# A change to a kernel

A Trainium2 kernel in raw Bass. Each change is traced through the code before it is run; then its result is given, and at the end why.

## The inputs

From the reference program:

~~~python
kernel_name = 'mk_conv_attn_hybrid_d2_conv_nchw128_r2_bd0cf8'
~~~

The reference program's inputs, by name, type and shape:

~~~text
x: float32 [16, 64, 56, 56]
L0_conv_w2: float32 [64, 64, 1, 3]
L0_conv_p6w: float32 [1, 64, 7, 1]
L0_conv_w7: float32 [64, 1, 1, 5]
L0_conv_w8: float32 [64, 1, 5, 5]
L0_conv_p9w: float32 [1, 1, 7, 64]
L1_attn_mask: bool [4, 2048]
L1_attn_wq_w: float32 [1024, 64]
L1_attn_wq_b: float32 [1024]
L1_attn_wk_w: float32 [1024, 64]
L1_attn_wk_b: float32 [1024]
L1_attn_wv_w: float32 [1024, 64]
L1_attn_wv_b: float32 [1024]
L1_attn_dense_w: float32 [64, 1024]
L1_attn_dense_b: float32 [64]
L1_ffn_gate_w: float32 [32, 64]
L1_ffn_gate_b: float32 [32]
L1_ffn_weight1: float32 [32, 65, 256]
L1_ffn_weight2: float32 [32, 257, 64]
~~~

## The kernel

This version passes the check below. Parts that the changes do not touch are left out, as marked.

~~~python
import math
import concourse.bass as bass
from concourse import mybir
from contextlib import ExitStack
F32, F16, BF16 = mybir.dt.float32, mybir.dt.float16, mybir.dt.bfloat16
ALU = mybir.AluOpType
ACT = mybir.ActivationFunctionType
AX = mybir.AxisListType
P = 128
IMAGES, C, H, W = 16, 64, 56, 56
S = H * W
PAIRS = IMAGES // 2
HEADS = 16
FEAT = HEADS * C
NCHUNK = FEAT // P
ROWS = 8
PIX = ROWS * W
NPIX = S // PIX
TILES = (S + P - 1) // P
LAST = S - (TILES - 1) * P
GROUP = 2 * PIX // P
GROUPS = [(g, min(GROUP, TILES - g)) for g in range(0, TILES, GROUP)]
NG = len(GROUPS)
SUB = PIX // 4
COLGROUP = 8
STEPS = 2 * NPIX
EXPERTS, HIDDEN = 32, 256
PADH, PITCH = H + 8, W + 6
GSIZE = 4 + PADH * PITCH + 8
PADH2, PADW2 = H + 6, W + 4
SPLIT = PITCH // 2
COLS = SPLIT + 6
HALFP = 2 * H
COLGROUPS = [(g, min(COLGROUP, COLS - g)) for g in range(0, COLS, COLGROUP)]
STRIP = 32
TURN = STRIP // 2
STRIPS = P // STRIP
KTILES = 2 * TILES
TAPS = [(8, k) for k in range(25)] + [(7, k) for k in (0, 1, 3, 4)]
POOL_UNITS = 3
POOL_PIECES = 25 * POOL_UNITS
DVE_PIECES = 25 * (NG - POOL_UNITS)
PIECES = DVE_PIECES + (len(TAPS) - 25) * NG
YT_TILES = [None, None, 0, 1]
SUM_TILES = [None, None, 1, 5]
STD_TILES = [None, None, 6, 10]
SCALE_TILES = [None, None, 8, 12]
SPLIT_TILES = [None, 0, 9, 13]
UTS_TILES = [None, 2, 12, 18]
DIAGONALS = 8
HALVES = (slice(0, C), slice(C, P))
CORR_SCALE = -1.0 / math.sqrt(S * 7 * C)
FIRST_TAPS = TAPS[:25 - DIAGONALS] + TAPS[25:]
FIRST_PIECES = len(FIRST_TAPS) * NG
STATS_TILE, MEAN_TILE, CENTRE_TILE, VAR_TILE, SPREAD_TILE, NORM_TILE = 3, 13, 13, 15, 16, 18
K_PIECES, FRONT_PIECES, Q_PIECES, DRAIN_PIECES = 1, PIECES, (1, 0, 0, 1), 1
PRODUCT_TILE, PRODUCT_SLOT, POOL_LAG = 20, 3, 4
TILE_PRODUCTS = KTILES - PRODUCT_TILE
SLOTS = 4 * STEPS
DEN_LAG, SUM_LAG, RECIP_LAG, COPY_LAG, RB_LAG, OUT_LAG, PARTS_LAG = 4, 5, 5, 9, 10, 11, 15
FOLD_SLOTS = {8 * n + (22 if n < NPIX - 2 else 20): n for n in range(NPIX)}
FRONT_SLOTS = {SLOTS + s: g for g, s in enumerate((1, 3, 5, 7))}
LN2_SLOTS = {31: 0, 47: 1, 61: 2, 69: 3}
ALL_SLOTS = 70
HIDING = 9
LN_EPS, GN_EPS, DEN_EPS = 1e-5, 1e-5, 1e-5
CONV_PARTS = [((2 * g * ROWS, (2 * g + 1) * ROWS), ROWS) for g in range(NG - 1)]
CONV_PARTS += [((H - ROWS, H - ROWS // 2), ROWS // 2)]
def slot_of_step(j, lag):
    return j >= lag and (j - lag) % 4 == 0 and (j - lag) // 4 < STEPS
def tile_rows(t):
    return LAST if t == TILES - 1 else P
class Signal:
    def __init__(self, sem, per_pair, setup=0, unit=1):
        self.sem, self.per, self.setup, self.unit = sem, per_pair, setup, unit
    def first(self, n):
        return self.sem, n * self.unit
    def at(self, pair, n):
        return self.sem, pair * (self.per * self.unit) + (self.setup + n) * self.unit
    def after(self, n):
        return self.sem, (self.setup + PAIRS * self.per + n) * self.unit
def program(nc, x, w2, p6w, w7, w8, p9w, wq_w, wq_b, wk_w, wk_b, wv_w, wv_b, dense_w, dense_b,
            gate_w, gate_b, weight1, weight2, ident_c, avg_c, cst_c, cs_c,
            out, t_keep, w_keep, o_keep, r_keep):
    ctx = ExitStack()
    with ctx:
        ctx.enter_context(nc.allow_non_contiguous_dma(reason="small weights"))
        def sb(name, shape, dtype=F32):
            return ctx.enter_context(nc.sbuf_tensor(name, shape, dtype))
        def signal(name, per_pair=0, setup=0, unit=1):
            return Signal(ctx.enter_context(nc.semaphore(name)), per_pair, setup, unit)
        arena = sb("arena", [P, S + GSIZE + PADH2 * PADW2])
        X = arena[:, 0:S]
        G = arena[:, S:S + GSIZE]
        def g_window(row, col, rows):
            at = 4 + row * PITCH + col
            return G[:, at:at + rows * PITCH].rearrange("p (h w) -> p h w", w=PITCH)[:, :, 0:W]
        T2 = arena[:, S + GSIZE:].rearrange("p (h w) -> p h w", w=PADW2)
        QSIZE = NCHUNK * PIX
        region = sb("region", [P, COLS * P + 2 * S])
        Q = [region[:, i * QSIZE:(i + 1) * QSIZE].rearrange("p (c n) -> p c n", n=PIX) for i in range(3)]
        UCOL = region[:, 0:COLS * P].rearrange("p (j c) -> p j c", c=P)
        un1 = region[:, 0:TILES * P]
        E = region[:, QSIZE:QSIZE + 2 * FEAT].rearrange("p (b f) -> p b f", b=2)
        AT = [region[:, QSIZE + (2 + i) * FEAT:QSIZE + (3 + i) * FEAT] for i in range(2)]
        KT = region[:, QSIZE + 4 * FEAT:QSIZE + 7 * FEAT].rearrange("p (b f) -> p b f", b=3)
        LG = region[0:C, COLS * P:COLS * P + S]
        WT = region[:, COLS * P:COLS * P + TILES * C].rearrange("p (t e) -> p t e", e=C)
        EW = region[0:C, COLS * P + S:COLS * P + 2 * S]
        Y = sb("Y", [P, S])
        un2 = sb("un2", [P, TILES * P])
        UN = {1: un1.rearrange("p (g c) -> p g c", c=C),
              2: un2[:, :].rearrange("p (g c) -> p g c", c=C)}
        UT = {1: un1.rearrange("p (t c) -> p t c", c=P), 2: un2[:, :].rearrange("p (t c) -> p t c", c=P)}
        SQ = sb("SQ", [P, 2 * GROUP, C])
        UHL = sb("UHL", [P, 2 * TILES, 2, C], F16)
        plane = sb("plane", [P, S])
        UTS = [plane[:, i * S // 2:(i + 1) * S // 2].bitcast(F16) for i in range(2)]
        U2 = plane[:, :]
        small = sb("small", [P, S])
        MW = [small[:, i * FEAT:(1 + i) * FEAT].rearrange("p (c o) -> p c o", o=P) for i in range(2)]
        KK = [small[:, 2 * FEAT + i * NCHUNK * STRIP:2 * FEAT + (i + 1) * NCHUNK * STRIP]
# ... lines 123 to 125 left out
        PRODUCT = [uhl.bitcast(F32)[:, i * 2 * PIX:(i + 1) * 2 * PIX] for i in range(3)]
        EQ = sb("EQ", [P, 2, 2, PIX])
        WKH, WKL, WQH, WQL = (sb(n, [P, FEAT], F16) for n in ("WKH", "WKL", "WQH", "WQL"))
        BD = sb("BD", [P, HEADS, P + 2])
# ... lines 130 to 133 left out
        RB = sb("RB", [P, 4, 2 * PIX])
        CST = sb("CST", [P, S])
        CS = sb("CS", [P, TILES, 2])
        IDN = sb("IDN", [P, P])
        IDH = sb("IDH", [P, P], F16)
        AVG = sb("AVG", [P, P])
        SEL = sb("SEL", [P, STRIP])
        FOLD = sb("FOLD", [P, C])
        GWT = sb("GWT", [P, C])
        BOTH = sb("BOTH", [P, C])
        UA = sb("UA", [P, 3, 2, C])
        DS = sb("DS", [P, PIX])
        OS = sb("OS", [P, 2, PIX])
        RR = sb("RR", [P, 2, SUB])
        PT = sb("PT", [C + 1, EXPERTS + 1, IMAGES])
        P6 = sb("P6", [P, 7])
        W8C = sb("W8C", [P, 25])
        W7C = sb("W7C", [P, 5])
        DBC = sb("DBC", [P, 1])
        GBC = sb("GBC", [C, 1])
        NEG1 = sb("NEG1", [P, 1])
        NEGH = sb("NEGH", [P, 1])
        BS = sb("BS", [P, NPIX, 6])
        MV = sb("MV", [P, 8])
        ST = sb("ST", [P, 2, 4, 2 * GROUP])
        MX = sb("MX", [C, 12])
        ps = {a: ctx.enter_context(nc.psum_tensor(f"ps_{a}", [P, 512 * (2 if a in "ABC" else 1)], F32))
              for a in "ABCDE"}
        turn = [0]
        def misc():
            turn[0] += 1
            return "ABC"[turn[0] % 3]
        def front_uses(first=0):
            return [(("t2", g), misc()) for g in range(first, NG)]
        def correlation_uses():
            return [(("ucol", g), misc()) for g in range(len(COLGROUPS))] + [("t3", "D")]
        def back_uses(routing):
            uses = [("t3t", "C"), (("conv", 0), "A"), (("conv", 1), "B"), (("yt", 0), "C"), (("conv", 2), "A"),
                    (("yt", 1), "B")]
            uses += [(("wt", 0), "C"), (("wt", 1), "B"), ("pool", "E")] if routing else []
            uses += [(("conv", 3), "C")] + ([("pool_turned", "E")] if routing else [])
            return uses + [(("uts", 0, 0), "D"), (("uts", 1, 0), "E")]
        def pair_uses(last):
            uses = []
            for k in range(KTILES):
                uses += [(("kp", k), "AB"[k % 2])]
                uses += [(("yt", YT_TILES.index(k)), "C")] if k in YT_TILES else []
                uses += [(("kv", 0, 0), "C")] if k == 2 else []
                if k in UTS_TILES:
                    uses += [(("uts", i, UTS_TILES.index(k)), "DE"[i]) for i in range(2)]
                uses += [("gmean", "E")] if k == MEAN_TILE and not last else []
                uses += [("gvar", "D")] if k == VAR_TILE and not last else []
                uses += [(("kv", 1, 0), "D"), (("kv", 1, 1), "E")] if k == TILES else []
            uses += [(("m", i, g), misc()) for i in range(2) for g in range(2)]
            for j in range(ALL_SLOTS):
                uses += [(("qp", *divmod(j, 4)), "AB"[j % 2])] if j < SLOTS else []
                uses += [(("fold", FOLD_SLOTS[j]), "E")] if j in FOLD_SLOTS else []
                uses += [(("yt2", LN2_SLOTS[j]), "BA"[j % 2])] if j in LN2_SLOTS else []
                uses += [(("rb", *divmod(j - COPY_LAG, 4)), "C")] if 0 <= j - COPY_LAG < SLOTS else []
                uses += [(("dsum", (j - SUM_LAG) // 4), "E")] if slot_of_step(j, SUM_LAG) else []
                uses += [(("den", (j - 2) // 4), "E")] if slot_of_step(j, 2) else []
                uses += [(("t2", FRONT_SLOTS[j]), "AB"[FRONT_SLOTS[j] % 2])] if j in FRONT_SLOTS and not last else []
                uses += [(("out", (j - OUT_LAG) // 4), "D")] if slot_of_step(j, OUT_LAG) else []
            uses += [] if last else correlation_uses()
            uses += [(("u2", g), misc()) for g in range(NG)]
            uses += [(("lg", g), misc()) for g in range(NG)]
            return uses + ([(("wt", g), misc()) for g in range(2)] + [("pool", "D"), ("pool_turned", "E")] if last
                           else back_uses(True))
        final_uses = [(("hid", 0), "A"), (("hid", 1), "B"), (("turn", 0), "C"), (("turn", 1), "A"), ("eo", "B")]
        final_uses += [(("add", q, n), "ABC"[(q * NPIX + n) % 3]) for q in range(PAIRS) for n in range(NPIX)]
        spans = {
            "setup": [(k, misc()) for k in ("wk", "wq", "wd", "vd", "w2", "gw")]
            + [("gmean", misc()), ("gvar", misc())] + front_uses() + correlation_uses() + back_uses(False),
            "loop": pair_uses(False), "last": pair_uses(True), "final": final_uses}
        order, base = {}, {}
        count = dict.fromkeys("ABCDE", 0)
        for span, uses in spans.items():
            base[span] = dict(count)
            for key, a in uses:
                count[a] += 1
                order[span, key] = (a, count[a] - base[span][a])
            if span == "loop":
                per_pair = {a: count[a] - base[span][a] for a in "ABCDE"}
                count = {a: base[span][a] + (PAIRS - 1) * per_pair[a] for a in "ABCDE"}
        filled_s = {a: signal(f"ps_{a}_filled") for a in "ABCDE"}
        emptied_s = {a: signal(f"ps_{a}_emptied") for a in "ABCDE"}
        spare = {a: int(a in "DE") for a in "ABCDE"}
        class Here:
            def __init__(self, span, pair=0):
                self.span, self.pair = span, pair
            def value(self, a, n):
                if self.span == "loop":
                    return self.pair * per_pair[a] + (base["loop"][a] + n)
                return base[self.span][a] + n
            def area(self, key):
                return ps[order[self.span, key][0]]
            def room(self, key):
                a, n = order[self.span, key]
                return emptied_s[a].sem, self.value(a, n - 1 + spare[a])
            def filled(self, key):
                a, n = order[self.span, key]
                return filled_s[a].sem, self.value(a, n)
            def emptied(self, key):
                a, n = order[self.span, key]
                return emptied_s[a].sem, self.value(a, n + spare[a])
            def all_emptied(self, keys):
                return list({order[self.span, k][0]: self.emptied(k) for k in keys}.values())
            def all_before(self, which="ABC"):
                return [(emptied_s[a].sem, self.value(a, spare[a])) for a in which]
            def fill(self, key):
                return filled_s[order[self.span, key][0]].sem, 1
            def empty(self, key):
                return emptied_s[order[self.span, key][0]].sem, 1
        def products_done(k, here):
            if k % TILES == TILES - 1:
                return here.filled(("kv", k // TILES, k // TILES))
            return kv_used.at(here.pair, k + 1 - k // TILES)
# ... lines 251 to 275 left out
        eq_ready = signal("eq_ready", 4 * STEPS)
# ... lines 277 to 296 left out
        WNAT = {n: v[:, 0:NCHUNK * P].rearrange("p (c s d) -> p c s d", s=2, d=C)
                for n, v in (("k", un2), ("q", region), ("v", plane))}
        WB = {n: v[:, NCHUNK * P:NCHUNK * P + NCHUNK] for n, v in (("k", un2), ("q", region), ("v", plane))}
        DN = Y[0:C, 0:FEAT]
        W2N = Y[:, FEAT:FEAT + 3 * C].rearrange("p (i k) -> p i k", k=3)
        W2B = Y[:, 1216:1216 + 3 * P].rearrange("p (k s i) -> p k s i", k=3, s=2)
        GWB = Y[0:C, 1600:1600 + P]
        P9N = Y[:, 1728:1728 + 7 * C].rearrange("p (k b) -> p k b", k=7)
        DIAG = region[:, COLS * P:COLS * P + DIAGONALS * C].rearrange("p (k c) -> p k c", c=C)
        WDT = Y[:, 2304:2304 + NCHUNK * C].rearrange("p (c o) -> p c o", o=C)
# ... lines 307 to 311 left out
        FOURS = EXPERTS // STRIPS
        HROWS = RB[:, :, :].rearrange("p b n -> p (b n)")[:, 0:FOURS * HIDDEN]
        HID = bd[:, 0:2 * FOURS * P].rearrange("p (g a b) -> p g a b", a=2, b=P)
        ONES = bd[0:1, 2 * FOURS * P:2 * FOURS * P + STRIP]
        EO = arena[:, 3 * S:3 * S + FOURS * C]
        OD = EQ[:, :, :, :].rearrange("p b c n -> p (b c n)")[:, 0:PAIRS * P].rearrange("p (q o) -> p q o", o=P)
        LAST_ORDER = [PAIRS - 1] + list(range(PAIRS - 1))
        lower, upper = slice(0, C), slice(C, P)
        ew = slice(COLS * P + S, COLS * P + 2 * S)
        rb = RB[:, :, :].rearrange("p b n -> p (b n)")
        LT = [Y[:, :], CST[:, :], small[:, 0:S], uhl.bitcast(F32)[:, 0:S], un2[:, 0:S], arena[:, S:2 * S],
              rb[:, 0:S], region[:, 0:S]]
        LW = [EW, region[upper, ew], plane[upper, :], plane[lower, :], arena[lower, 0:S],
              arena[upper, 2 * S:3 * S], arena[upper, 0:S], arena[lower, 2 * S:3 * S]]
        LFULL = [region[:, ew], region[:, ew], plane[:, :], plane[:, :], arena[:, 0:S],
                 arena[:, 2 * S:3 * S], arena[:, 0:S], arena[:, 2 * S:3 * S]]
        LDUE = [[1], [1], [2, 3], [3], [4, 6], [5, 7], [6], [7]]
        block = ctx.enter_context(nc.Block())
        @block.sync
        def _(sp):
# ... lines 332 to 354 left out
            def pair_of_images(here):
# ... lines 356 to 362 left out
                for s in range(STEPS):
# ... lines 364 to 368 left out
                    for h in range(2):
                        if s >= 1:
                            sp.wait_ge(*here.filled(("rb", s - 1, 2 * h + 1)))
                        for i in range(2):
                            at = HEADS * (s % 2) + NCHUNK * i + 4 * h
                            sp.dma_start(RB[HALVES[i], 2 * h:2 * h + 2, :].rearrange("p b n -> p (b n)"),
                                         bass.AP(r_keep.tensor, r_keep.offset + at * PIX,
                                                 [[0, C], [1, 4 * PIX]]))\
                                .then_inc(spread_loaded[h].sem, 16)
                sp.wait_ge(*here.emptied(("fold", NPIX - 1)))
                if here.span == "loop":
                    sp.dma_start(t_keep[bass.ds(pair * P, P), :], Y[:, :]).then_inc(t_stored.sem, 16)
# ... lines 381 to 386 left out
            def load_t(k):
                q = LAST_ORDER[k]
                sp.dma_start(LT[k], t_keep[q * P:(q + 1) * P, :]).then_inc(last_t[k - 1].sem, 16)
            def load_w(k):
                q = LAST_ORDER[k]
                sp.dma_start(LW[k], w_keep[q * C:(q + 1) * C, :]).then_inc(last_w[k - 1].sem, 16)
# ... lines 393 to 405 left out
            load_t(3)
            sp.wait_ge(*Here("last").emptied("pool_turned"))
            sp.dma_start(B2S, weight2[:, HIDDEN:HIDDEN + 1, :].rearrange("e a o -> a e o"))\
                .then_inc(w2_loaded.sem, 16)
            load_t(4)
            sp.wait_ge(*end.emptied(("hid", 1)))
            load_w(4)
            load_t(5)
            load_w(5)
            sp.wait_ge(*end.emptied("eo"))
            for j in range(STRIPS):
                sp.dma_start(o_keep.rearrange("i (g j) o -> j i g o", j=STRIPS)[j],
# ... lines 418 to 438 left out
        def _(pool):
# ... lines 440 to 452 left out
            def deviations(sums, std, pair, g, turn):
                pool.wait_ge(*sums.at(pair, g + 1))
                pool.tensor_scalar(ST[:, g % 2, 2, :], ST[:, g % 2, 1, :], 1.0 / C, LN_EPS, ALU.mult, ALU.add)\
                    .then_inc(variance.sem, 1)
                pool.wait_ge(*turn)
                pool.tensor_tensor(out=ST[:, g % 2, 3, :], in0=ST[:, g % 2, 2, :], op=ALU.pow,
                                   in1=NEGH[:, 0:1].broadcast_to([P, 2 * GROUP])).then_inc(std.sem, 1)
            def group_norm(here):
                pool.wait_ge(*here.emptied("gvar"))
                pool.tensor_tensor(out=MV[:, 7:8], in0=MV[:, 6:7], in1=NEGH[:, 0:1], op=ALU.pow)\
                    .then_inc(gn_scale.sem, 1)
            def pair_of_images(here):
                pair = here.pair
                def tap_sum(m):
                    cut = slice(m % POOL_UNITS * 2 * PIX, (m % POOL_UNITS + 1) * 2 * PIX)
                    if m >= POOL_UNITS:
                        pool.wait_ge(*pool_taps.at(pair + 1, m - POOL_UNITS + 1))
                    pool.wait_ge(*product_ready.at(pair + 1, m + 1))
                    pool.tensor_tensor(out=X[:, cut], in0=X[:, cut], in1=PRODUCT[m % 3],
                                       op=ALU.add).then_inc(pool_taps.sem, 1)
                for k in range(KTILES):
                    i, t = divmod(k, TILES)
                    if i == 0 and t % GROUP == 0:
                        pool.wait_ge(*un1_ready.at(pair, t // GROUP + 1))
# ... lines 477 to 503 left out
            pair_of_images(Here("last", PAIRS - 1))
            pool.wait_ge(*Here("last").emptied("pool_turned"))
            pool.memset(OD, 0.0).then_inc(od_zeroed.sem, 1)
        @block.scalar
        def _(act):
            act.wait_ge(*zeroed.first(1))
            act.wait_ge(*loaded.first(1))
            def front(here, groups):
                for g in groups:
                    key, (parts, rows) = ("t2", g), CONV_PARTS[g]
                    act.wait_ge(*here.filled(key))
                    for b, row in enumerate(parts):
                        for i in range(2):
                            src = here.area(key)[HALVES[i ^ b], i * 512:i * 512 + rows * W]
                            ins = act.activation(T2[HALVES[i], 3 + row:3 + row + rows, 2:2 + W],
                                                 src.rearrange("p (h w) -> p h w", w=W), ACT.Copy)
                    ins.then_inc(*here.empty(key))
            def tokens(here, which, g):
                key, (t, m) = ({1: "yt", 2: "yt2"}[which], g), GROUPS[g]
                act.wait_ge(*here.filled(key))
                src = here.area(key)[:, 0:m * P].rearrange("p (t c) -> p t c", c=P)
                full = m if g < NG - 1 else m - 1
                ins = act.activation(UT[which][:, t:t + full, :], src[:, 0:full], ACT.Copy)
                if full < m:
                    ins = act.activation(UT[which][0:LAST, t + full, :], src[0:LAST, full], ACT.Copy)
                ins.then_inc(*here.empty(key))
            def high_part(pair, g):
                t, m = GROUPS[g]
                act.wait_ge(*un1_ready.at(pair, g + 1))
                act.activation(UHL[:, 2 * t:2 * t + 2 * m, 0, :], UN[1][:, 2 * t:2 * t + 2 * m, :], ACT.Copy)\
                    .then_inc(u_high.sem, 1)
            def split_tokens(here, g):
                for i in range(2):
                    key, (t, m) = ("uts", i, g), GROUPS[g]
                    n = min(S - t * P, m * P)
                    act.wait_ge(*here.filled(key))
                    act.activation(UTS[i][:, t * P:t * P + n], here.area(key)[:, 0:512].bitcast(F16)[:, 0:n],
                                   ACT.Copy).then_inc(*here.empty(key))
            def routing_weights(here):
                for g in range(2):
                    key, m = ("wt", g), (16 if g == 0 else TILES - 16)
                    act.wait_ge(*here.filled(key))
                    src = here.area(key)[:, 0:m * C].rearrange("p (t e) -> p t e", e=C)
                    full = m if g == 0 else m - 1
                    ins = act.activation(WT[:, 16 * g:16 * g + full, :], src[:, 0:full], ACT.Copy)
                    if full < m:
                        ins = act.activation(WT[0:LAST, 16 * g + full, :], src[0:LAST, full], ACT.Copy)
                    ins.then_inc(*here.empty(key))
            def pool_sums(here):
                act.wait_ge(*here.filled("pool"))
                act.activation(OS[:, 1, 0:P], here.area("pool")[:, 0:P], ACT.Copy).then_inc(*here.empty("pool"))
            def pooled(here):
                act.wait_ge(*here.filled("pool_turned"))
                for i in range(2):
                    ins = act.activation(
                        PT[0:C, 0:EXPERTS, bass.ds(2 * here.pair + i, 1)].rearrange("p e a -> p (e a)"),
                        here.area("pool_turned")[0:C, i * EXPERTS:(i + 1) * EXPERTS], ACT.Copy)
                ins.then_inc(*here.empty("pool_turned"))
            def columns(here):
                for g, (j, m) in enumerate(COLGROUPS):
                    key = ("ucol", g)
                    act.wait_ge(*here.filled(key))
                    act.activation(UCOL[0:HALFP, j:j + m, :],
                                   here.area(key)[0:HALFP, 0:m * P].rearrange("p (j c) -> p j c", c=P),
                                   ACT.Copy).then_inc(*here.empty(key))
# ... lines 569 to 582 left out
            def shares(here):
                act.wait_ge(*lmax_ready.at(here.pair, 1))
                act.activation(EW, LG, ACT.Exp, bias=MX[:, 8:9], accum_out=MX[:, 9:10])\
                    .then_inc(exp_ready.sem, 1)
                act.wait_ge(*l2_ready.at(here.pair, 1))
                act.activation(L2, L2, ACT.Exp, bias=MX[:, 8:9]).then_inc(exp_ready.sem, 1)
            def tap_product(here, pair, m):
                g, k = m % POOL_UNITS, m // POOL_UNITS
                if m == 0:
                    act.wait_ge(*g_ready.at(pair, 1))
                if m >= 3:
                    act.wait_ge(*pool_taps.at(pair, m - 2))
                act.activation(PRODUCT[m % 3].rearrange("p (h w) -> p h w", w=W),
                               g_window(2 * g * ROWS + 2 * (k // 5), 2 * (k % 5) - 4, 2 * ROWS),
                               ACT.Copy, scale=W8C[:, k:k + 1]).then_inc(product_ready.sem, 1)
            def spread_out(here, s, cc):
                key = ("rb", s, cc)
                act.wait_ge(*spread_loaded[cc // 2].at(here.pair, s + 1))
                act.wait_ge(*here.room(key))
                act.activation(here.area(key)[:, :].rearrange("p (c n) -> p c n", c=2)[:, :, 0:PIX],
                               RB[:, cc].rearrange("p (c n) -> p c n", c=2), ACT.Copy)\
                    .then_inc(*here.fill(key))
            def products_out(here, i):
                for b in range(1 + i):
                    key = ("kv", i, b)
                    wide = FEAT // (1 + i)
                    act.wait_ge(*here.filled(key))
                    act.activation(AT[i][:, b * wide:(b + 1) * wide], here.area(key)[:, 0:wide], ACT.Copy)\
                        .then_inc(*here.empty(key))
            def pair_of_images(here):
                pair = here.pair
                for k in range(KTILES):
                    r = tile_rows(k % TILES)
                    act.wait_ge(*here.filled(("kp", k)))
                    act.activation(E[0:r, k % 2], here.area(("kp", k))[0:r, :], ACT.Exp,
                                   bias=NEG1[0:r, 0:1]).then_inc(e_ready.sem, 1)
                    if k in YT_TILES:
                        tokens(here, 1, YT_TILES.index(k))
                    if k in SPLIT_TILES[2:]:
                        high_part(pair, SPLIT_TILES.index(k))
                    if k in UTS_TILES:
                        split_tokens(here, UTS_TILES.index(k))
                    if here.span == "loop" and k >= PRODUCT_TILE:
                        tap_product(here, pair + 1, k - PRODUCT_TILE)
                    if k == TILES + 2:
                        products_out(here, 0)
                products_out(here, 1)
                for j in range(ALL_SLOTS):
                    if j < SLOTS:
                        key = ("qp", *divmod(j, 4))
                        act.wait_ge(*here.filled(key))
                        act.activation(EQ[:, j % 2], here.area(key)[:, :]
                                       .rearrange("p (c n) -> p c n", c=2)[:, :, 0:PIX],
                                       ACT.Exp, bias=NEG1[:, 0:1]).then_inc(eq_ready.sem, 1)
                    if here.span == "loop" and PRODUCT_SLOT <= j < PRODUCT_SLOT + POOL_PIECES - TILE_PRODUCTS:
                        tap_product(here, pair + 1, TILE_PRODUCTS + j - PRODUCT_SLOT)
                    if j in LN2_SLOTS and j >= SLOTS:
                        tokens(here, 2, LN2_SLOTS[j])
                    if 0 <= j - COPY_LAG < SLOTS:
                        spread_out(here, *divmod(j - COPY_LAG, 4))
                    if j in LN2_SLOTS and j < SLOTS:
                        tokens(here, 2, LN2_SLOTS[j])
                    if here.span == "loop" and j in FRONT_SLOTS:
                        front(here, [FRONT_SLOTS[j]])
                if here.span == "loop":
                    columns(here)
                for g, (t, m) in enumerate(GROUPS):
                    key, n = ("u2", g), min(S - t * P, m * P)
                    act.wait_ge(*here.filled(key))
                    act.activation(U2[:, t * P:t * P + n], here.area(key)[:, 0:n], ACT.Copy)\
                        .then_inc(*here.empty(key))
                for g in range(NG):
                    key = ("lg", g)
                    act.wait_ge(*here.filled(key))
                    for n in range(2 * g, min(2 * g + 2, NPIX)):
                        ins = act.activation(LG[:, n * PIX:(n + 1) * PIX], here.area(key)[HALVES[n % 2], 0:PIX],
                                             ACT.Identity, bias=GBC[:, 0:1])
                    ins.then_inc(*here.empty(key))
                if here.span == "loop":
                    back(here, pair + 1, True)
                else:
                    shares(here)
                    routing_weights(here)
                    pool_sums(here)
                    pooled(here)
            start = Here("setup")
            act.wait_ge(*zeroed.first(2))
            front(start, range(NG))
            columns(start)
            back(start, 0, False)
            for pair in range(PAIRS - 1):
                pair_of_images(Here("loop", pair))
            pair_of_images(Here("last", PAIRS - 1))
            end = Here("final")
            for b in range(2):
                key, wide = ("hid", b), FOURS // 2 * HIDDEN
# ... lines 679 to 682 left out
        def _(dve):
            links = [0]
            now = [vstep.first]
            def link(ins):
                links[0] += 1
                ins.then_inc(vstep.sem, 1)
                dve.wait_ge(*now[0](links[0]))
# ... lines 690 to 744 left out
            def group_norm(pair, n):
                if n == 0:
                    dve.wait_ge(*x_loaded.at(pair, 1))
                dve.bn_stats(out=BS[:, n, :], in_=X[:, n * PIX:(n + 1) * PIX]).then_inc(stats.sem, 1)
                if n == NPIX - 1:
                    dve.wait_ge(*stats.at(pair, NPIX))
                    dve.bn_aggr(out=MV[:, 0:2], in_=BS[:, :, :]).then_inc(gn_mean.sem, 1)
            def group_norm_variance(here):
                dve.wait_ge(*here.filled("gmean"))
                link(dve.tensor_copy(MV[:, 2:3], here.area("gmean")[:, 0:1]))
                link(dve.tensor_tensor(out=MV[:, 3:4], in0=MV[:, 0:1], in1=MV[:, 2:3], op=ALU.subtract))
                link(dve.tensor_tensor(out=MV[:, 4:5], in0=MV[:, 3:4], in1=MV[:, 3:4], op=ALU.mult))
                dve.tensor_tensor(out=MV[:, 5:6], in0=MV[:, 4:5], in1=MV[:, 1:2], op=ALU.add)\
                    .then_inc(*here.empty("gmean"))
            def group_norm_spread(here):
                dve.wait_ge(*here.filled("gvar"))
                dve.tensor_scalar(MV[:, 6:7], here.area("gvar")[:, 0:1], GN_EPS, None, ALU.add)\
                    .then_inc(*here.empty("gvar"))
            def group_norm_apply(pair):
                dve.wait_ge(*gn_scale.at(pair, 1))
                dve.tensor_scalar(g_window(4, 0, H), X.rearrange("p (h w) -> p h w", w=W),
                                  MV[:, 2:3], MV[:, 7:8], ALU.subtract, ALU.mult).then_inc(g_ready.sem, 1)
            piece = [0]
            def depthwise(here, pair, count, limit=PIECES):
                first = here.span == "setup"
                end = min(piece[0] + count, FIRST_PIECES if first else limit)
                for m in range(piece[0], end):
# ... lines 772 to 791 left out
                    else:
                        window, w = T2[:, row + 3:row + rows + 3, k:k + W], W7C
                        if k == 0:
                            dve.wait_ge(*here.emptied(("t2", g)))
                    chunk = X[:, row * W:(row + rows) * W].rearrange("p (h w) -> p h w", w=W)
                    dve.scalar_tensor_tensor(out=chunk, in0=window, scalar=w[:, k:k + 1], in1=chunk,
# ... lines 798 to 830 left out
            def norm_part(here, which, sums, g, part):
# ... lines 832 to 834 left out
                if part == 0:
                    dve.wait_ge(*here.emptied(({1: "yt", 2: "yt2"}[which], g)))
                    link(dve.tensor_reduce(out=st[:, 0], in_=u, axis=AX.X, op=ALU.add))
                    link(dve.tensor_scalar(st[:, 3], st[:, 0], 1.0 / C, None, ALU.mult))
# ... lines 839 to 846 left out
            def norm_sums(here, which, sums, g):
                for part in range(4):
                    norm_part(here, which, sums, g, part)
            def norm_scale(which, std, pair, g):
                t, m = GROUPS[g]
                u = UN[which][:, 2 * t:2 * t + 2 * m, :]
                st = ST[:, g % 2, :, 0:2 * m]
                dve.wait_ge(*std.at(pair, g + 1))
                return dve.tensor_tensor(out=u, in0=u, op=ALU.mult,
                                         in1=st[:, 3].unsqueeze(2).broadcast_to([P, 2 * m, C]))
            def norm1_scale(pair, g):
                t, m = GROUPS[g]
                link(norm_scale(1, ln1_std, pair, g))
                dve.memset(UN[1][:, 2 * t:2 * t + 2 * m, C - 1:C], 1.0).then_inc(un1_ready.sem, 1)
            def low_part(pair, g):
                t, m = GROUPS[g]
                dve.wait_ge(*u_high.at(pair, g + 1))
                dve.tensor_tensor(out=UHL[:, 2 * t:2 * t + 2 * m, 1, :], op=ALU.subtract,
                                  in0=UN[1][:, 2 * t:2 * t + 2 * m, :],
                                  in1=UHL[:, 2 * t:2 * t + 2 * m, 0, :]).then_inc(u_split.sem, 1)
            def routing(here):
                for w in here.all_emptied([("lg", g) for g in range(NG)]):
                    dve.wait_ge(*w)
                if here.span == "loop":
                    dve.wait_ge(*pool_taps.at(here.pair + 1, POOL_PIECES))
                link(dve.max(out=MX[:, 0:8], in_=LG))
                dve.tensor_scalar(MX[:, 8:9], MX[:, 0:1], -1.0, None, ALU.mult).then_inc(lmax_ready.sem, 1)
                dve.match_replace(out=L2, in_to_replace=MX[:, 0:8], in_values=LG, imm_value=LOW)\
                    .then_inc(l2_ready.sem, 1)
            def shares(here):
                dve.wait_ge(*exp_ready.at(here.pair, 2))
                link(dve.tensor_tensor(out=EW, in0=EW, in1=L2, op=ALU.subtract))
                link(dve.reciprocal(MX[:, 10:11], MX[:, 9:10]))
                dve.tensor_scalar(EW, EW, MX[:, 10:11], None, ALU.mult).then_inc(w_ready.sem, 1)
# ... lines 881 to 902 left out
            def k_features(here, k):
                r, key = tile_rows(k % TILES), ("kp", k)
                dve.wait_ge(*e_ready.at(here.pair, k + 1))
                if k == 0:
                    dve.wait_ge(*w_stored.at(here.pair, 0))
                if k >= 3:
                    dve.wait_ge(*products_done(k - 3, here))
                dve.scalar_tensor_tensor(out=KT[0:r, k % 3], in0=E[0:r, k % 2], scalar=1.0,
                                         in1=here.area(key)[0:r, :], op0=ALU.min, op1=ALU.max)\
                    .then_inc(*here.empty(key))
            def head_matrices(here, i):
                for g in range(2):
                    key = ("m", i, g)
                    dve.wait_ge(*here.filled(key))
                    m = here.area(key)[:, :].rearrange("p (c n) -> p c n", n=256)
                    dve.tensor_copy(MW[i][:, 4 * g:4 * g + 4, :], m[:, :, 0:P])
                    for hh in range(2):
                        for cs in range(2):
                            half = slice(hh * C, (hh + 1) * C)
                            ins = dve.tensor_copy(KK[i][half, 4 * g:4 * g + 4, cs * TURN + 2 * g + hh],
                                                  m[half, :, P + cs])
                    ins.then_inc(*here.empty(key))
            def q_features(here, s, cc):
                n, key = 4 * s + cc, ("qp", s, cc)
                dve.wait_ge(*eq_ready.at(here.pair, n + 1))
                if s >= 3:
                    dve.wait_ge(*(here.filled(("out", s - 3)) if cc == 3
                                  else q_used.at(here.pair, 3 * (s - 3) + cc + 1)))
                dve.scalar_tensor_tensor(
                    out=Q[s % 3][:, 2 * cc:2 * cc + 2, :], in0=EQ[:, cc % 2], scalar=1.0,
                    in1=here.area(key)[:, :].rearrange("p (c n) -> p c n", c=2)[:, :, 0:PIX],
                    op0=ALU.min, op1=ALU.max).then_inc(*here.empty(key))
            def q_scale(here, s, cc):
                key = ("rb", s, cc)
                q = Q[s % 3][:, 2 * cc:2 * cc + 2, :]
                dve.wait_ge(*here.filled(key))
                dve.tensor_tensor(out=q, in0=q, op=ALU.mult,
                                  in1=here.area(key)[:, :].rearrange("p (c n) -> p c n", c=2)[:, :, 0:PIX])\
                    .then_inc(*here.empty(key))
            def den_parts(here, s):
                n = s // 2
                dve.wait_ge(*here.filled(("den", s)))
                dve.tensor_tensor(out=DS[:, :], in0=here.area(("den", s))[:, 0:PIX],
                                  in1=CST[:, n * PIX:(n + 1) * PIX], op=ALU.mult)\
                    .then_inc(*here.empty(("den", s)))
            def den_guard(here, s):
                dve.wait_ge(*here.filled(("dsum", s)))
                dve.tensor_scalar(RR[:, 0], here.area(("dsum", s))[:, 0:SUB], DEN_EPS, None, ALU.add)\
                    .then_inc(*here.empty(("dsum", s)))
            def den_reciprocal(here, s):
                dve.wait_ge(*here.emptied(("dsum", s)))
                if s >= 1:
                    dve.wait_ge(*recip_stored.at(here.pair, s))
                dve.reciprocal(RR[:, 1], RR[:, 0]).then_inc(recip_ready.sem, 1)
            def out_parts(here, s):
                n = s // 2
                dve.wait_ge(*here.filled(("out", s)))
                dve.tensor_tensor(out=OS[:, s % 2], in0=here.area(("out", s))[:, 0:PIX],
                                  in1=CST[:, n * PIX:(n + 1) * PIX], op=ALU.mult)\
                    .then_inc(*here.empty(("out", s)))
            def out_residual(here, n):
                cut = slice(n * PIX, (n + 1) * PIX)
                dve.wait_ge(*here.filled(("fold", n)))
                dve.scalar_tensor_tensor(out=Y[:, cut], in0=here.area(("fold", n))[:, 0:PIX],
                                         scalar=DBC[:, 0:1], in1=Y[:, cut], op0=ALU.add, op1=ALU.add)\
                    .then_inc(*here.empty(("fold", n)))
            def pair_of_images(here):
# ... lines 970 to 992 left out
                for j in range(ALL_SLOTS):
                    if slot_of_step(j, PARTS_LAG):
                        out_parts(here, (j - PARTS_LAG) // 4)
                    if 1 <= j <= SLOTS:
                        q_features(here, *divmod(j - 1, 4))
                    if 0 <= j - RB_LAG < SLOTS:
                        q_scale(here, *divmod(j - RB_LAG, 4))
                    if j in FOLD_SLOTS:
                        out_residual(here, FOLD_SLOTS[j])
# ... lines 1002 to 1012 left out
                    if conv:
                        depthwise(here, pair + 1, Q_PIECES[j % 4], DVE_PIECES) if j < SLOTS + POOL_LAG else \
                            depthwise(here, pair + 1, DRAIN_PIECES)
                norm_sums(here, 2, ln2_sums, NG - 1)
# ... lines 1017 to 1057 left out
        def _(pe):
# ... lines 1059 to 1070 left out
            pe.wait_ge(*prepared.first(4))
            pe.wait_ge(*start.emptied("wd"))
            pe.wait_ge(*start.room("vd"))
            for h in range(HEADS):
# ... lines 1075 to 1086 left out
            pe.transpose(start.area("gw")[:, 0:C], GWB, IDN[0:C, 0:C]).then_inc(*start.fill("gw"))
            pe.wait_ge(*start.emptied("gw"))
            def group_norm(here, pair, key):
                pe.wait_ge(*(gn_mean.at(pair, 1) if key == "gmean" else here.emptied("gmean")))
                pe.wait_ge(*here.room(key))
                column = MV[:, 0:1] if key == "gmean" else MV[:, 5:6]
                pe.matmul(here.area(key)[:, 0:1], AVG[:, :], column, start=True, stop=True)\
                    .then_inc(*here.fill(key))
# ... lines 1095 to 1108 left out
            def columns(here):
                for g, (j, m) in enumerate(COLGROUPS):
                    key = ("ucol", g)
                    pe.wait_ge(*here.room(key))
                    for a in range(m):
                        at = 4 + 4 * PITCH + j + a
                        ins = pe.transpose(here.area(key)[0:HALFP, a * P:(a + 1) * P],
                                           G[:, at:at + (HALFP - 1) * SPLIT + 1:SPLIT], IDN[:, :])
                    ins.then_inc(*here.fill(key))
                for w in here.all_emptied([("ucol", g) for g in range(len(COLGROUPS))]):
                    pe.wait_ge(*w)
                pe.wait_ge(*here.room("t3"))
            def correlations(here, first, end):
                for j in range(first, end):
                    for half in HALVES:
                        ins = pe.matmul(here.area("t3")[half, 0:4 * C], UCOL[0:HALFP, j, half],
                                        UCOL[0:HALFP, j:j + 7:2, half], start=j == 0, stop=j == SPLIT - 1)
                if end == SPLIT:
                    ins.then_inc(*here.fill("t3"))
            def turned_correlations(here):
                pe.wait_ge(*here.emptied("t3"))
                pe.wait_ge(*here.room("t3t"))
                for i in range(3):
                    for half in HALVES:
                        ins = pe.matmul(here.area("t3t")[half, i * C:(i + 1) * C], OS[half, 0, i * C:(i + 1) * C],
                                        IDN[half, half], start=True, stop=True)
                ins.then_inc(*here.fill("t3t"))
            def conv(here, g):
# ... lines 1137 to 1139 left out
                def quarters(weights, window, start, stop):
                    for b, row in enumerate(parts):
                        for i in range(2):
                            ins = pe.matmul(here.area(key)[HALVES[i ^ b], i * 512:i * 512 + rows * W],
                                            weights[HALVES[i]], window(row)[HALVES[i]], start=start, stop=stop)
                    return ins
# ... lines 1146 to 1149 left out
                if g == 0:
                    pe.wait_ge(*here.emptied("t3t"))
                    for w in here.all_emptied([("t2", m) for m in range(NG)]):
                        pe.wait_ge(*w)
# ... lines 1154 to 1157 left out
            def to_tokens(here, which, g):
                key, (t, m) = ({1: "yt", 2: "yt2"}[which], g), GROUPS[g]
                pe.wait_ge(*here.room(key))
                for a in range(m):
                    r, at = tile_rows(t + a), (t + a) * P
                    ins = pe.transpose(here.area(key)[0:r, a * P:(a + 1) * P], Y[:, at:at + r], IDN[:, :])
                ins.then_inc(*here.fill(key))
            def split_tokens(here, pair, g):
                pe.wait_ge(*u_split.at(pair, g + 1))
                for i in range(2):
                    key, (t, m) = ("uts", i, g), GROUPS[g]
                    pe.wait_ge(*here.room(key))
                    half = here.area(key)[:, 0:512].bitcast(F16)
                    for a in range(m):
                        r = tile_rows(t + a)
                        ins = pe.transpose(half[:, a * P:a * P + r],
                                           UHL[0:r, 2 * (t + a) + i].rearrange("p s c -> p (s c)"), IDH[0:r, 0:r])
                    ins.then_inc(*here.fill(key))
            def routing_weights(here):
                pe.wait_ge(*w_ready.at(here.pair, 1))
                for g in range(2):
                    key = ("wt", g)
                    pe.wait_ge(*here.room(key))
                    for t in range(16 * g, min(16 * g + 16, TILES)):
                        r = tile_rows(t)
                        ins = pe.transpose(here.area(key)[0:r, t % 16 * C:(t % 16 + 1) * C],
                                           EW[:, t * P:t * P + r], IDN[0:C, 0:C])
                    ins.then_inc(*here.fill(key))
            def pool_tokens(here):
                for w in here.all_emptied([("wt", 0), ("wt", 1)]):
                    pe.wait_ge(*w)
                pe.wait_ge(*here.room("pool"))
                for t in range(TILES):
                    r, half = tile_rows(t), HALVES[t % 2]
                    ins = pe.matmul(here.area("pool")[half, 0:P], WT[0:r, t, :], UT[2][0:r, t, :],
                                    start=t < 2, stop=t >= TILES - 2)
                ins.then_inc(*here.fill("pool"))
            def pool_turned(here):
                pe.wait_ge(*here.emptied("pool"))
                pe.wait_ge(*here.room("pool_turned"))
                for i in range(2):
                    half, experts = HALVES[i], slice(i * EXPERTS, (i + 1) * EXPERTS)
                    ins = pe.matmul(here.area("pool_turned")[0:C, experts], OS[:, 1, half],
                                    BOTH[:, experts], start=True, stop=True)
                ins.then_inc(*here.fill("pool_turned"))
            def back(here, pair, routing):
# ... lines 1204 to 1206 left out
                for g in (0, 1):
                    pe.wait_ge(*here.emptied(("conv", g)))
                    to_tokens(here, 1, g)
                    if g == 0:
# ... lines 1211 to 1218 left out
            def k_project(here, k):
                key, (i, t) = ("kp", k), divmod(k, TILES)
                r = tile_rows(t)
                if i == 0 and t in [g for g, _ in GROUPS[1:]]:
# ... lines 1223 to 1231 left out
            def k_products(here, k):
                i, t = divmod(k, TILES)
                r = tile_rows(t)
                if t == 0:
                    for b in range(1 + i):
                        pe.wait_ge(*here.room(("kv", i, b)))
                pe.wait_ge(*here.emptied(("kp", k)))
                pe.wait_ge(*ua_ready.at(here.pair, k + 1))
                for n in range(2):
# ... lines 1241 to 1249 left out
            def head_matrices(here, i):
                for b in range(1 + i):
                    pe.wait_ge(*here.emptied(("kv", i, b)))
                for g in range(2):
                    key = ("m", i, g)
                    pe.wait_ge(*here.room(key))
                    for h in range(8 * g, 8 * g + 8):
                        c = h // 2 % 4
                        half = slice(h % 2 * C, (h % 2 + 1) * C)
                        ins = pe.matmul(here.area(key)[half, c * 256:c * 256 + P + 2],
                                        AT[i][:, h * C:(h + 1) * C], BD[:, h, :], start=True, stop=True)
                    ins.then_inc(*here.fill(key))
            def q_project(here, s, cc):
                n, i = divmod(s, 2)
                key = ("qp", s, cc)
                pe.wait_ge(*here.room(key))
                for a in range(2):
                    c = 2 * cc + a
                    for m, w in enumerate((WQH, WQL)):
                        ins = pe.matmul(here.area(key)[:, a * 512:a * 512 + PIX], w[:, c * P:(c + 1) * P],
                                        UTS[i][:, n * PIX:(n + 1) * PIX], start=m == 0, stop=m == 1)
                ins.then_inc(*here.fill(key))
            def q_denominators(here, s, g):
                key, i = ("den", s), s % 2
                if g == 0:
                    pe.wait_ge(*here.room(key))
                    if s < 2:
                        for w in here.all_emptied([("m", i, 0), ("m", i, 1)]):
                            pe.wait_ge(*w)
                for w in here.all_emptied([("qp", s, 2 * g), ("qp", s, 2 * g + 1)]):
                    pe.wait_ge(*w)
                for j in range(STRIPS):
# ... lines 1282 to 1286 left out
            def q_sums(here, s):
                key = ("dsum", s)
                pe.wait_ge(*here.emptied(("den", s)))
                pe.wait_ge(*here.room(key))
                for q in range(STRIPS):
                    ins = pe.matmul(here.area(key)[q * STRIP:(q + 1) * STRIP, 0:SUB], SEL[:, :],
                                    DS[:, q * SUB:(q + 1) * SUB], start=True, stop=True)
                ins.then_inc(*here.fill(key))
            def q_output(here, s, cc):
                key, i = ("out", s), s % 2
                if cc == 0:
                    pe.wait_ge(*here.room(key))
                pe.wait_ge(*here.emptied(("rb", s, cc)))
                for c in (2 * cc, 2 * cc + 1):
                    ins = pe.matmul(here.area(key)[:, 0:PIX], MW[i][:, c, :], Q[s % 3][:, c, :],
                                    start=c == 0, stop=c == NCHUNK - 1)
                if cc == 3:
                    ins.then_inc(*here.fill(key))
                else:
                    ins.then_inc(q_used.sem, 1)
            def q_fold(here, n):
                key = ("fold", n)
                pe.wait_ge(*here.emptied(("out", 2 * n + 1)))
                pe.wait_ge(*here.room(key))
                for i in range(2):
                    ins = pe.matmul(here.area(key)[i * C:(i + 1) * C, 0:PIX], FOLD[:, :], OS[:, i],
                                    start=True, stop=True)
                ins.then_inc(*here.fill(key))
            def pair_of_images(here):
# ... lines 1316 to 1333 left out
                for j in range(ALL_SLOTS):
                    if j < SLOTS:
                        q_project(here, *divmod(j, 4))
                    if j in FOLD_SLOTS:
                        q_fold(here, FOLD_SLOTS[j])
                    if j in LN2_SLOTS:
                        pe.wait_ge(*here.emptied(("fold", min(2 * LN2_SLOTS[j] + 1, NPIX - 1))))
                        to_tokens(here, 2, LN2_SLOTS[j])
                    if slot_of_step(j, SUM_LAG):
                        q_sums(here, (j - SUM_LAG) // 4)
                    if here.span == "loop" and j in FRONT_SLOTS:
                        front(here, pair + 1, [FRONT_SLOTS[j]])
                    if 0 <= j - OUT_LAG < SLOTS:
                        q_output(here, *divmod(j - OUT_LAG, 4))
                    if slot_of_step(j, DEN_LAG):
                        q_denominators(here, (j - DEN_LAG) // 4, 1)
# ... lines 1350 to 1389 left out
            pe.wait_ge(*w1_loaded.after(1))
            pe.wait_ge(*Here("last").emptied("pool_turned"))
            for b in range(2):
                key = ("hid", b)
# ... lines 1394 to 1401 left out
            for b in range(2):
                key = ("turn", b)
                pe.wait_ge(*end.emptied(("hid", b)))
                pe.wait_ge(*end.room(key))
                for n in range(FOURS):
# ... lines 1407 to 1409 left out
            for b in range(2):
                pe.wait_ge(*end.emptied(("turn", b)))
            pe.wait_ge(*ones_ready.after(1))
            pe.wait_ge(*w2_loaded.after(1))
# ... lines 1414 to 1434 left out
VSETUP = 50
VLOOP = 44
LOW = -3.0e38
_INS = ["x", "L0_conv_w2", "L0_conv_p6w", "L0_conv_w7", "L0_conv_w8", "L0_conv_p9w", "L1_attn_wq_w",
# ... lines 1439 to 1453 left out
def kernel(**inputs):
# ... lines 1455 to 1463 left out
    for name, a in arrays.items():
        args.append(nc.dram_tensor(name, a.shape, mybir.dt.from_np(a.dtype), kind="ExternalInput").ap())
    args.append(nc.dram_tensor("out", (IMAGES, C, H, W), F32, kind="ExternalOutput").ap())
    args.append(nc.dram_tensor("t_keep", (IMAGES * C, S), F32, kind="Internal").ap())
    args.append(nc.dram_tensor("w_keep", (IMAGES * EXPERTS, S), F32, kind="Internal").ap())
    args.append(nc.dram_tensor("o_keep", (IMAGES, EXPERTS, C), F32, kind="Internal").ap())
    args.append(nc.dram_tensor("r_keep", (2 * HEADS, PIX), F32, kind="Internal").ap())
# ... lines 1471 to 1474 left out
~~~

## The check

Each version is built for the chip and then run in the instruction-level simulator with its race detector on. The run must end, and the outputs must be finite and agree with the reference within bounds. A version can fail by a data race, a semaphore race, a deadlock, NaN or inf, wrong values, a read of memory that it has not written, or a refusal by the build. The simulator fills memory that was never written with NaN and refuses most reads of bytes that still belong to an earlier tile.

## Change 1, to the kernel above

~~~diff
--- before.py
+++ after.py
@@ -62,6 +62,8 @@
 FRONT_SLOTS = {SLOTS + s: g for g, s in enumerate((1, 3, 5, 7))}
 LN2_SLOTS = {31: 0, 47: 1, 61: 2, 69: 3}
 ALL_SLOTS = 70
+EARLY_AREAS = "ABCABC"
+DRAIN_AREAS = {57: "B", 59: "A", 61: "B", 63: "A"}
 HIDING = 9
 LN_EPS, GN_EPS, DEN_EPS = 1e-5, 1e-5, 1e-5
 CONV_PARTS = [((2 * g * ROWS, (2 * g + 1) * ROWS), ROWS) for g in range(NG - 1)]
@@ -186,10 +188,10 @@
                 uses += [(("kv", 1, 0), "D"), (("kv", 1, 1), "E")] if k == TILES else []
             uses += [(("m", i, g), misc()) for i in range(2) for g in range(2)]
             for j in range(ALL_SLOTS):
-                uses += [(("qp", *divmod(j, 4)), "AB"[j % 2])] if j < SLOTS else []
+                uses += [(("qp", *divmod(j, 4)), EARLY_AREAS[j] if j < 6 else "AB"[j % 2])] if j < SLOTS else []
                 uses += [(("fold", FOLD_SLOTS[j]), "E")] if j in FOLD_SLOTS else []
                 uses += [(("yt2", LN2_SLOTS[j]), "BA"[j % 2])] if j in LN2_SLOTS else []
-                uses += [(("rb", *divmod(j - COPY_LAG, 4)), "C")] if 0 <= j - COPY_LAG < SLOTS else []
+                uses += [(("rb", *divmod(j - COPY_LAG, 4)), DRAIN_AREAS.get(j, "C"))] if 0 <= j - COPY_LAG < SLOTS else []
                 uses += [(("dsum", (j - SUM_LAG) // 4), "E")] if slot_of_step(j, SUM_LAG) else []
                 uses += [(("den", (j - 2) // 4), "E")] if slot_of_step(j, 2) else []
                 uses += [(("t2", FRONT_SLOTS[j]), "AB"[FRONT_SLOTS[j] % 2])] if j in FRONT_SLOTS and not last else []
@@ -630,6 +632,8 @@
                 for j in range(ALL_SLOTS):
                     if j < SLOTS:
                         key = ("qp", *divmod(j, 4))
+                        if 2 <= j < 9:
+                            act.wait_ge(*here.emptied(("qp", *divmod(j - 2, 4))))
                         act.wait_ge(*here.filled(key))
                         act.activation(EQ[:, j % 2], here.area(key)[:, :]
                                        .rearrange("p (c n) -> p c n", c=2)[:, :, 0:PIX],
~~~

### Trace

1. Hunks, in order.
 - Constants: `EARLY_AREAS` and `DRAIN_AREAS` are added; nothing runs.
 - Use table: `qp` for j = 0..5 moves from A,B,A,B,A,B to A,B,C,A,B,C. `rb` at slots 57, 59, 61, 63 moves from C to B, A, B, A. PSUM areas A, B, C and their `filled_s`/`emptied_s` counts shift.
 - ScalarE: for j = 2..8 a wait on `emptied(("qp", j-2))` precedes the `filled` wait. It concerns `EQ[:, j % 2]`.

2. Numbers. S = 3136, PIX = 448, NPIX = 7, STEPS = 14, SLOTS = 56, NG = 4. `rb` runs at slots 9..64. `FRONT_SLOTS` is 57, 59, 61, 63 with t2 on A, B, A, B. `LN2_SLOTS` 31, 47, 61, 69 are odd, so yt2 is always on A. A, B and C are each two banks wide, so an `rb` or `qp` of two 448-column halves at 0 and 512 fits any of them.

3. `EQ`: is it overwritten before VectorE has read it? Formerly qp j reused the area of qp j-2, so `filled` implied the read was over. With three areas, qp 2 sits on C, no longer on the area of qp 0, so that implication goes. The added wait names qp j-2, whose `emptied` increment sits on the `scalar_tensor_tensor` that reads `EQ[:, cc % 2]`. For j = 6 the A predecessor is qp 3 and the wait covers qp 4; for j = 7 it covers qp 5. At j = 8 the predecessor is qp 6 already, and at j = 9 it is qp 7. The range 2..8 has no gap. At j = 0 and 1 areas A and B still carry the chain from the previous pair's qp 54 and 55.

4. Can that wait deadlock? ScalarE at j needs VectorE's `q_features` for j-2, which needs `eq_ready` j-1, issued two ScalarE trips earlier. The old area reuse had the same dependency.

5. Early C. Qp 2 waits `room`, the emptying of the last `m` on C. The four `m` uses rotate over three areas, and the two of i = 1 include at least one of A or B, so qp 0 or qp 1 already had to wait for a `head_matrices(…, 1)` use. Qp 5 follows qp 2, and `rb` at slot 9 follows qp 5, emptied at VectorE slot 6. `q_denominators` passes pairs (A,B), (C,A), (B,C), (A,B), so the dictionary in `all_emptied` drops none.

6. Do table order and program order agree in the drain?
 - A: qp 54, t2 0 (57), rb 50 (59), yt2 2 (61), t2 2 (61), rb 54 (63), yt2 3 (69).
 - B: qp 55, rb 48 (57), t2 1 (59), rb 52 (61), t2 3 (63).
 ScalarE at 61 runs `tokens`, `spread_out`, `front`; TensorE runs `to_tokens`, then `front`. Both match the table.

7. Is there a cycle? Rb 48 needs qp 55 emptied, at VectorE slot 56. T2 1 needs rb 48 emptied, at VectorE slot 58, before any `DRAIN_PIECES` step at j >= 60. Rb 50 needs t2 0, emptied by ScalarE at 57. Yt2 2 needs rb 50 and fold 5, both done at VectorE slot 60. T2 2 needs yt2 2, emptied by ScalarE before its own `front`. Rb 52 needs t2 1, from ScalarE 59. T2 3 needs rb 52, emptied at VectorE 62. Rb 54 needs t2 2, from ScalarE 61. Yt2 3 needs rb 54, from VectorE 64. Every edge points backwards. The TensorE body of `front` and some VectorE slot lines are left out; the room discipline is taken from the printed lines.

8. `RB` reload. The DMA for s = 13 waits `filled(("rb", 12, 1))`, slot 58 on C, while rb 48 now increments B. Does that leave the read of `RB[:, 0]` open? Both reads are ScalarE activations in program order; the Trainium skill's PSUM page gives that queue as strict FIFO and says engine-attached updates fire on completion. The printed `front` likewise signals several activations by the last one. For h = 1, rb 51 on C follows rb 50 likewise.

9. Mixed increments: A and B `filled_s` now rise from TensorE and ScalarE, and `emptied_s` from VectorE and ScalarE. Each fill waits for the emptying of its predecessor, so increments on one area are serial. `q_output` waits each `emptied(("rb", s, cc))` under its own area.

10. Totals: `per_pair` and `base` are computed from the same table, and `misc()` is not called in the altered lines, so later rotation stays. The last span omits t2: A becomes qp 54, rb 50, yt2 2, rb 54, yt2 3, and B qp 55, rb 48, rb 52; both remain in program order. ScalarE may write PSUM in fp32, and later matmuls on A and B in printed lines open with `start` or transpose, so no accumulation picks up `rb` data.

11. Forecast: no fault found. The riskiest new access is ScalarE's write of `EQ[:, j % 2]` while a third area lets TensorE run ahead; `act.wait_ge(*here.emptied(("qp", *divmod(j - 2, 4))))` closes it. Remaining doubt lies in the left-out lines of the drain.

Verdict before the run: it passes the check (chance of passing: 88 in 100).

### Result

The version passed the check. It also gave the right result on a Trainium2 chip.

## Why change 1 passed

A near version failed with a data race:

~~~text
RaceCondition: Single-core race (core 0)
WRITE(EQ) without proper synchronization with prior op READ(EQ) which is DVE instruction #317, but this WRITE is only synchronized with DVE instructions through #316.
Prior Instruction I-9801 : DVE TensorScalarPtr wait:S[eq_ready]>=1 out=[dt.float32@region_set:[[11008, 128], [1, 896]]] in=[dt.float32@EQ_set:[[1792, 128], [1, 896]], 1, dt.float32@ps_A_set:[[1024, 128], [512, 2], [1, 448]]] op0=AluOpType.min reverse0=False op1=AluOpType.max reverse1=False apply_transpose=False is_tensor_scalar_addr=False is_scalar_tensor_tensor=True is_tensor_tensor_scan=False negate_second_output=False  update:S[ps_A_emptied]++1
[cut]
~~~

From that version to this one:

~~~diff
--- before.py
+++ after.py
@@ -633,4 +633,6 @@
                     if j < SLOTS:
                         key = ("qp", *divmod(j, 4))
+                        if 2 <= j < 9:
+                            act.wait_ge(*here.emptied(("qp", *divmod(j - 2, 4))))
                         act.wait_ge(*here.filled(key))
                         act.activation(EQ[:, j % 2], here.area(key)[:, :]
~~~

The weak point is the two-slot buffer `EQ[:, j % 2]`. With the old `"AB"[j % 2]`, qp j refilled the area of qp j-2, so `filled` for qp j already implied that VectorE had finished reading that EQ slot. `EARLY_AREAS = "ABCABC"` breaks this. Qp 2 sits on C and needs only the last `m` use there, qp 3 follows qp 0 on A, and so on up to qp 7, which follows qp 4 on B. From j = 8 the predecessor is qp j-2 again.

The near version lacks only `act.wait_ge(*here.emptied(("qp", *divmod(j - 2, 4))))`. Its message names a VectorE read of EQ with `wait:S[eq_ready]>=1`, reading `ps_A` and updating `ps_A_emptied`: the `q_features` instruction of qp 0. The unsynchronized WRITE(EQ) is likely the Exp activation of qp 2, whose id is cut.

The deciding rule comes from the message: a write must be ordered after the read it replaces. The added wait names the semaphore that the read increments, and `2 <= j < 9` covers every j from 2 to 7 (8 is spare). The wait itself adds no new dependency over the old rotation: `filled` for qp j then already required qp j-2 to be emptied. The only wait that `q_features` makes for these j-2 (s below 3) is on `eq_ready` from ScalarE's trip j-2; the VectorE work ahead of it in the queue is partly in left-out lines, and the pass shows no deadlock there.

The trace in hindsight. Step 3 decided it: it found that three areas cut the implied order on EQ, which the near version's message shows, and that the added wait restores it, which this version's pass bears out. The recount agrees: qp 6 follows qp 3, qp 7 follows qp 4, qp 8 follows qp 6; `rb` 48, 50, 52 and 54 fall in slots 57, 59, 61 and 63. Steps 6 and 7 rested partly on left-out lines (TensorE's `front`, some VectorE slots); the simulator pass settles the doubt about a deadlock or race in the drain for that run, and the chip's right result is separate evidence.

To carry over. When a rotation of PSUM areas is widened, check every other buffer whose reuse was ordered only through the old rotation, here a two-slot SBUF buffer, and check that an explicit wait covers every index until the old rotation resumes.
